# A change to a kernel

A Trainium2 kernel in raw Bass. Each change is traced through the code before it is run; then its result is given, and at the end why.

## The inputs

From the reference program:

~~~python
kernel_name = 'mk_flamingo_gated_d2_seqx_r4_d0e684'
~~~

The reference program's inputs, by name, type and shape:

~~~text
x: float32 [16, 100, 256]
ctx_1024: float32 [16, 361, 256]
g_xattn: float32 [2]
g_ffn: float32 [2]
L0_xattn_in_proj_weight: float32 [768, 256]
L0_xattn_in_proj_bias: float32 [768]
L0_xattn_out_proj_weight: float32 [256, 256]
L0_xattn_out_proj_bias: float32 [256]
L0_xattn_lambda_q1: float32 [8]
L0_xattn_lambda_k1: float32 [8]
L0_xattn_lambda_q2: float32 [8]
L0_xattn_lambda_k2: float32 [8]
L0_ffn_Wq: float32 [16, 16, 256]
L0_ffn_bq: float32 [16, 16]
L0_ffn_Wk: float32 [16, 16, 256]
L0_ffn_bk: float32 [16, 16]
L0_ffn_Wv: float32 [16, 16, 256]
L0_ffn_bv: float32 [16, 16]
L0_ffn_We: float32 [8, 256, 256]
L0_ffn_be: float32 [8, 256]
L0_ffn_Wsw: float32 [8, 256]
L0_ffn_bsw: float32 [8]
L0_ffn_gamma: float32 [256]
L0_ffn_beta: float32 [256]
L1_xattn_W: float32 [256, 512]
L1_xattn_b: float32 [256]
L1_ffn_Wr: float32 [256, 8]
L1_ffn_W1: float32 [8, 256, 384]
L1_ffn_W2: float32 [8, 384, 256]
L1_ffn_W3: float32 [8, 256, 384]
~~~

## The kernel

This version passes the check below. Parts that the changes do not touch are left out, as marked.

~~~python
from contextlib import ExitStack
import math
import concourse.bass as bass
from concourse import mybir
F32 = mybir.dt.float32
BF16 = mybir.dt.bfloat16
ALU = mybir.AluOpType
ACT = mybir.ActivationFunctionType
AX = mybir.AxisListType
B, T, D = 16, 100, 256
S = 361
H, HD = 16, 16
SUB = HD // 2
KC = D // 128
SC = 3
SP_ = SC * 128
SCALING = 1.0 / math.sqrt(SUB)
LAMBDA_INIT = 0.8 - 0.6 * math.exp(-0.3 * 0)
EPS = 1e-5
RING = 3
BRING = 4
K_PARTS = (0, 0, 0, 1, 1, 2)
Q_PARTS = (0, 1, 2, 0, 1, 0)
G = len(K_PARTS)
E = 8
CAP = int(1.2 * B * T / E)
# ... lines 27 to 29 left out
ROWS = 16 * G
def batch(off, i=None, stride=3):
    return (i, off, stride)
def later(n, d):
    return (n[0], n[1] + d, n[2])
def count(n, per, extra):
    return n[1] * per + extra if n[0] is None else n[0] * (n[2] * per) + (n[1] * per + extra)
def slot(n, ring=3):
    return n[1] % ring
# ... lines 39 to 41 left out
def uses_value(n, per, ring=None):
    return (uses(n, ring) + 1) * per
def exists(n, total=16):
    return n[0] is not None or 0 <= n[1] < total
def at(n, width=1):
    if n[0] is None:
        return slice(n[1] * width, n[1] * width + width)
    return bass.ds(n[0] * (n[2] * width) + n[1] * width, width)
def at_batch(tensor, n):
    return tensor[:, n[1], :] if n[0] is None else tensor[:, at(n), :].rearrange("p b d -> p (b d)")
def wait(eng, sem, value):
    if not isinstance(value, int) or value > 0:
        eng.wait_ge(sem, value)
def waits(eng, settled, *pairs):
    if all(isinstance(v, int) for _, v in pairs):
        for sem, value in pairs:
            wait(eng, sem, value)
        return
    values = [(sem, v if isinstance(v, int) else eng.snap(eng.to_reg(v))) for sem, v in pairs]
    eng.wait_ge(*settled)
    for sem, value in values:
        wait(eng, sem, value)
def schedule(eng, body, first, last, rolled=2, stride=3, turns=4):
    for n in range(first, rolled):
        body(batch(n, stride=stride))
    with eng.Fori(0, turns) as i:
        for u in range(stride):
            body(batch(rolled + u, i, stride))
    for n in range(rolled + stride * turns, last + 1):
        body(batch(n, stride=stride))
def cross_attention(nc, x, ctxT, w, X1, pooled, prefetch, prefetched, consts):
    with ExitStack() as ctx:
        sb = lambda name, shape, dt=F32: ctx.enter_context(nc.sbuf_tensor("a_" + name, shape, dt))
        ps = lambda name: ctx.enter_context(nc.psum_tensor("a_" + name, [128, 512], F32))
        sem = lambda name: nc.alloc_semaphore("a_" + name)
# ... lines 77 to 86 stand in the diff
        gate, tgate = sb("gate", [128, 1]), sb("tgate", [128, 1])
        coef = sb("coef", [128, 4, 4])
        xin = ring("xin", [T, D])
        ctxs = ring("ctx", [128, KC, S])
        Kst = ring("Kst", [ROWS + 2, H, SP_], BF16)
        Qst = ring("Qst", [ROWS + 2, H, 2 * T], BF16)
        V = ring("V", [128, SC, H, 32])
        mx = ring("mx", [T, 2 * H])
# ... lines 95 to 98 left out
        qf = sb("qf", [128, KC, 2, T])
# ... lines 100 to 102 left out
        mrow = [sb(f"mrow{a}", [H, 2, T], BF16) for a in range(2)]
        probs = [sb(f"probs{k}", [128, 4 * T]) for k in range(6)]
        O = sb("O", [128, 4, 2 * T])
# ... lines 106 to 115 stand in the diff
        kst_in = [sem(f"kst_in{s}") for s in range(RING)]
        qst_in = [sem(f"qst_in{s}") for s in range(RING)]
        mrow_in = [[sem(f"mrow_in{a}{s}") for s in range(RING)] for a in range(2)]
        ln_steps, rstd_ok, xn_ok = sem("ln_steps"), sem("rstd_ok"), sem("xn_ok")
        csum_ok = sem("csum_ok")
        qsplit, ksplit = sem("qsplit"), sem("ksplit")
        m_filled, m_reduced = sem("m_filled"), sem("m_reduced")
        e_filled, e_done = sem("e_filled"), sem("e_done")
        av_done, o_ok = sem("av_done"), sem("o_ok")
# ... lines 125 to 128 left out
        TURNS = [("f0", -1), ("f1", -1), ("p0", 2), ("p1", 2), ("p2", 2), ("f2", -1), ("p3", 2),
                 ("f3", -1), ("p4", 2), ("mA", 1), ("p5", 2), ("p6", 2), ("mB", 1)]
        NAMES = [u for u, _ in TURNS]
        filled = {u: sem("filled_" + u) for u in NAMES}
        taken = {u: sem("taken_" + u) for u in NAMES}
        bank = {u: pX[k % 2] for k, u in enumerate(NAMES)}
        def free_bank(eng, n, u):
            k = NAMES.index(u)
            before = [(n, *t) for t in TURNS[:k]][::-1] + [(later(n, -1), *t) for t in TURNS][::-1]
            for m, name, d in before:
# ... lines 139 to 159 stand in the diff
                nF, nM, nP, nL = later(n, -1), later(n, 1), later(n, 2), later(n, 3)
                if exists(nL):
                    load(nL)
                if exists(nF):
                    sp.dma_start(xres[slot(nF)][:], x[at(nF)]).then_inc(res_in[slot(nF)], 16)
# ... lines 165 to 171 left out
                if exists(nP):
                    waits(sp, loaded, (ksplit, count(nP, 4, 4)))
                    for g in range(G):
                        sp.dma_start(Kst[slot(nP)][16 * g:16 * g + 16, :, 0:S], kpart[:, K_PARTS[g]]).then_inc(kst_in[slot(nP)], 16)
                if exists(nM):
                    rows(nM, 1)
            def rows(n, a):
# ... lines 179 to 185 stand in the diff
                sp.dma_start(dst, src).then_inc(prefetched, 16)
            schedule(sp, body, 0, B, rolled=1)
            sp.wait_ge(part_ok, 2)
            sp.dma_start(pooled_dram, part[:]).then_inc(part_out, 16)
# ... lines 190 to 206 stand in the diff
                src = full[:].rearrange("p c s t -> p c (s t)") if full is qf else full[:]
                pool.tensor_copy(part[:, 0], src).then_inc(steps, 1)
                pool.wait_ge(steps, count(n, 4, 1))
                pool.tensor_tensor(rem[:], src, part[:, 0], ALU.subtract).then_inc(steps, 1)
                waits(pool, started, (steps, count(n, 4, 2)))
                pool.tensor_copy(part[:, 1], rem[:]).then_inc(steps, 1)
                pool.wait_ge(steps, count(n, 4, 3))
                pool.tensor_tensor(part[:, 2], rem[:], part[:, 1], ALU.subtract).then_inc(steps, 1)
            def body(n):
                nF, nP = later(n, -1), later(n, 2)
                if exists(nP):
# ... lines 218 to 223 stand in the diff
                    split(nP, qf, qrem, qpart, qsplit, taken["p1"], qst_in)
                    split(nP, kf, krem, kpart, ksplit, taken["p3"], kst_in)
            schedule(pool, body, -2, B)
        AT = dict(f0=0, f1=2, p0=3, p1=5, p2=7, f2=8, p3=9, f3=11, p4=12, mA=15, p5=16, p6=18, mB=24)
# ... lines 228 to 234 stand in the diff
                    return
                free_bank(pe, n, u)
# ... lines 237 to 271 left out
                elif u == "f3":
                    pe.wait_ge(taken["f2"], count(stage, 1, 1))
                    for c in range(KC):
                        mm = pe.matmul(X[0:T, 0:D], attnT[:, c, :], Wo[:, c, :], start=(c == 0), stop=(c == KC - 1))
# ... lines 276 to 281 stand in the diff
                for j in range(2):
                    h = 4 * q + 2 * half + j
                    mm = pe.matmul(pE[k % 2][:, 2 * T * j:2 * T * (j + 1)], Kst[slot(n)][:, h, 128 * c:128 * (c + 1)],
                                   Qst[slot(n)][:, h, :], start=True, stop=True)
                mm.then_inc(e_filled, 1)
            def m_tile(n, j):
# ... lines 288 to 305 stand in the diff
            def body(n):
                for k in range(24):
# ... lines 308 to 315 left out
                        if AT[u] == k:
                            use(n, u)
# ... lines 318 to 325 stand in the diff
                mm = pe.matmul(pM[0][0:B, 0:D], csum[:, c, :], W2[:, c, :], start=(c == 0), stop=(c == KC - 1))
# ... lines 327 to 333 stand in the diff
            dve.wait_ge(lam_exp, 1)
            dve.tensor_tensor(lam[:], lame[:, 1:2], lame[:, 0:1], ALU.subtract).then_inc(lam_ok, 1)
            dve.wait_ge(lam_ok, 1)
            dve.tensor_scalar(lam[:], lam[:], -LAMBDA_INIT, 1.0 - LAMBDA_INIT, ALU.add, ALU.mult).then_inc(lam_ok, 1)
            dve.memset(coef[:], 1.0 - LAMBDA_INIT).then_inc(coef_ok, 1)
            dve.wait_ge(lam_ok, 2)
            dve.wait_ge(coef_ok, 1)
            dve.tensor_scalar(coef[:, 1:4:2, :], coef[:, 1:4:2, :], 0.0, lam[:, 0:1], ALU.mult, ALU.add).then_inc(coef_ok, 1)
# ... lines 342 to 348 stand in the diff
                dve.bn_stats(stats[:], xin[s][:]).then_inc(ln_steps, 1)
                waits(dve, loaded, (ln_steps, count(n, 3, 1)))
# ... lines 351 to 357 left out
            def take(n, u):
# ... lines 359 to 363 left out
                if u == "p1":
                    wait(dve, qsplit, count(stage, 4, 0))
                    for s in range(2):
                        r = slice(64 * s, 64 * s + 64)
# ... lines 368 to 379 stand in the diff
                    if exists(m):
                        dve.wait_ge(mrow_in[a][slot(m)], uses_value(m, 32))
                    dve.tensor_scalar(mrow[a][:, 0, :], X[0:16, 0:T], -1.0, None, ALU.mult).then_inc(msplit[a], 1)
                    dve.wait_ge(msplit[a], count(stage, 1, 1))
                    dve.scalar_tensor_tensor(mrow[a][:, 1, :], X[0:16, 0:T], -1.0, mrow[a][:, 0, :], ALU.mult, ALU.subtract).then_inc(taken[u], 1)
# ... lines 385 to 396 left out
                elif u == "f3":
                    dve.wait_ge(resb_ok, count(stage, 1, 1))
                    dve.scalar_tensor_tensor(at_batch(X1, stage), X[0:T, 0:D], tgate[0:T, 0:1], xres[slot(stage)][:], ALU.mult, ALU.add).then_inc(taken[u], 1)
            def body(n):
                nM, nP = later(n, 1), later(n, 2)
# ... lines 402 to 421 stand in the diff
            dve.wait_ge(part_ok, 1)
# ... lines 423 to 428 stand in the diff
            act.wait_ge(weights_in, 16 * 7)
            def take(n, u):
                stage = later(n, dict(TURNS)[u])
# ... lines 432 to 435 left out
                if u == "p0":
                    wait(act, filled["p1"], count(stage, 1, 0))
                    act.activation(xnT[:].rearrange("p c t -> p (c t)"), X[:, 0:KC * T], ACT.Copy).then_inc(taken[u], 1)
                elif u in ("p2", "p3"):
                    m = int(u[1]) - 2
# ... lines 441 to 456 stand in the diff
                        if k >= 8 and k % 6 == 2:
                            sums_out(n, k // 6 - 1)
                        act.wait_ge(e_filled, count(n, 24, k + 1))
                        wait(act, av_done, count(n, 12, (k - 6) // 2 + 1))
# ... lines 461 to 479 stand in the diff
            for name, value in starts.items():
                pool.memset(c[name][:], value).then_inc(made, 1)
            pool.wait_ge(made, len(starts))
# ... lines 483 to 495 left out
            pool.tensor_copy(c["numbers"][:], whole[:]).then_inc(made, 1)
            pool.wait_ge(made, len(starts) + len(selects) + 2)
        @block.scalar
        def _(act):
            act.dma_start(c["tgates"][:], gates.partition_broadcast(128)).then_inc(gates_in, 16)
# ... lines 501 to 514 stand in the diff
    bslot = lambda n: slot(n, BRING)
    with ExitStack() as ctx:
        sb = lambda name, shape, dt=F32: ctx.enter_context(nc.sbuf_tensor("b_" + name, shape, dt))
        ps = lambda name: ctx.enter_context(nc.psum_tensor("b_" + name, [128, 512], F32))
        sem = lambda name: nc.alloc_semaphore("b_" + name)
        ring = lambda name, shape, dt=F32: [sb(f"{name}{s}", shape, dt) for s in range(BRING)]
        ident, identb, neg_half = consts["ident"], consts["identb"], consts["neg_half"]
        far_s, far_t = consts["far_s"], consts["far_t"]
        behind, floor = consts["behind"], consts["floor"]
        Wq, Wk, Wv, Wr, qkb, vb, rb = (W[n_] for n_ in ("wq", "wk", "wv", "wr", "qkb", "vb", "rb"))
        Kst = ring("Kst", [ROWS + 3, H, T], BF16)
        Qst = ring("Qst", [ROWS + 3, H, T], BF16)
        V = ring("V", [T, H, 32])
        mxr = ring("mxr", [T, H])
        mx = ring("mx", [T, H])
# ... lines 530 to 533 left out
        part = sb("part", [128, 3, 2 * KC, T], BF16)
        mrow, mrem = sb("mrow", [H, 3, T], BF16), sb("mrem", [H, T])
        probs = [sb(f"probs{k}", [T, 4 * T]) for k in range(4)]
        O = sb("O", [128, 4, T])
        expm = sb("expm", [T, H])
        later_sum, total = sb("later_sum", [T, H, HD + 1]), sb("total", [T, H, HD + 1])
# ... lines 540 to 546 stand in the diff
        ln_steps, rstd_ok, xn_ok = sem("ln_steps"), sem("rstd_ok"), sem("xn_ok")
        split_steps = sem("split_steps")
        m_filled, m_reduced, m_floored, m_steps = sem("m_filled"), sem("m_reduced"), sem("m_floored"), sem("m_steps")
        e_filled, e_done, av_done, o_ok = sem("e_filled"), sem("e_done"), sem("av_done"), sem("o_ok")
        expm_ok, f_steps, hid_kept = sem("expm_ok"), sem("f_steps"), sem("hid_kept")
        TURNS = [("f1", -1), ("f0", -1), ("p0", 3), ("p1", 3), ("mA", 1), ("f2", -1), ("p2", 3), ("f3", -1)]
        NAMES = [u for u, _ in TURNS]
        filled = {u: sem("filled_" + u) for u in NAMES}
        taken = {u: sem("taken_" + u) for u in NAMES}
        bank = {u: pX[k % 2] for k, u in enumerate(NAMES)}
        def free_bank(eng, n, u):
            k = NAMES.index(u)
            before = [(n, *t) for t in TURNS[:k]][::-1] + [(later(n, -1), *t) for t in TURNS][::-1]
            for m, name, d in before:
                if bank[name] is bank[u] and exists(later(m, d)):
                    wait(eng, taken[name], count(later(m, d), 1, 1))
                    return
        block = ctx.enter_context(nc.Block())
# ... lines 565 to 570 stand in the diff
                    waits(sp, loaded, (m_steps, count(nM, 3, 3)))
                    for r in range(3):
                        sp.dma_start(Qst[bslot(nM)][ROWS + r:ROWS + r + 1, :, :], mrow[:, r, :]).then_inc(mrow_in[bslot(nM)], 16)
                if exists(nP):
                    waits(sp, loaded, (e_filled, count(nP, 4, 4 * (1 - BRING))), (split_steps, count(nP, 4, 4)))
                    for g in range(G):
                        sp.dma_start(Qst[bslot(nP)][16 * g:16 * g + 16, :, :], part[:, Q_PARTS[g], 0:KC]).then_inc(qst_in[bslot(nP)], 16)
                        sp.dma_start(Kst[bslot(nP)][16 * g:16 * g + 16, :, :], part[:, K_PARTS[g], KC:2 * KC]).then_inc(kst_in[bslot(nP)], 16)
# ... lines 579 to 585 stand in the diff
                    pool.wait_ge(consts_ok, k)
                pool.memset(out, value).then_inc(consts_ok, 1)
            started = (consts_ok, len(inits))
            pool.wait_ge(*started)
            def body(n):
                nF, nP = later(n, -1), later(n, 3)
                if exists(nP):
                    pool.wait_ge(ln_steps, count(nP, 3, 3))
                    pool.tensor_tensor(rstd[:], ve[:], neg_half[0:T, :], ALU.pow).then_inc(rstd_ok, 1)
                if exists(nF):
                    waits(pool, started, (f_steps, count(nF, 4, 4)))
                    pool.tensor_copy(at_batch(HID, nF), hid[:]).then_inc(hid_kept, 1)
                if exists(nP):
                    for k in range(2):
                        pool.wait_ge(split_steps, count(nP, 4, 2 * k + 1))
                        out = part[:, 2] if k else rem[:]
                        pool.tensor_tensor(out, rem[:] if k else qk[:], part[:, k], ALU.subtract).then_inc(split_steps, 1)
            schedule(pool, body, -3, B, **run)
# ... lines 604 to 610 stand in the diff
                    return
                free_bank(pe, n, u)
# ... lines 613 to 645 left out
            def m_tile(n, k):
                if k == 0:
                    pe.wait_ge(qst_in[bslot(n)], uses_value(n, 16 * G))
                    pe.wait_ge(kst_in[bslot(n)], uses_value(n, 16 * G))
                wait(pe, m_reduced, count(n, 4, k - 1))
                pe.matmul(pM[k % 2][0:T, 0:4 * T], identb[0:T, 0:T], far_s[:], start=True, stop=True)
                for j in range(4):
                    mm = pe.matmul(pM[k % 2][0:T, T * j:T * (j + 1)], Qst[bslot(n)][0:ROWS, 4 * k + j, :],
# ... lines 654 to 659 stand in the diff
                pe.matmul(pE[k % 2][0:T, 0:4 * T], identb[0:T, 0:T], far_t[:], start=True, stop=True)
                for j in range(4):
# ... lines 662 to 674 left out
            def body(n):
                for step in ("m0 m1 f1 f0 m2 m3 p0 e0 p1 mA e1 f2 a0 p2 e2 a1 f3 e3 a2 a3").split():
                    k = int(step[1]) if step != "mA" else None
                    if step in NAMES:
                        use(n, step)
                    elif step[0] == "m":
                        if exists(later(n, 1)):
                            m_tile(later(n, 1), k)
                    elif exists(n):
                        (e_tile if step[0] == "e" else av)(n, k)
            schedule(pe, body, -3, B, **run)
        @block.vector
# ... lines 687 to 693 stand in the diff
                dve.bn_aggr(mv[:], stats[:]).then_inc(ln_steps, 1)
                dve.wait_ge(ln_steps, count(n, 3, 2))
# ... lines 696 to 744 left out
            def body(n):
                nM, nP = later(n, 1), later(n, 3)
# ... lines 747 to 770 left out
        def _(act):
# ... lines 772 to 793 left out
            def body(n):
                nF, nP = later(n, -1), later(n, 3)
# ... lines 796 to 833 left out
def running_count(dve, link, totals, bufs):
    a, b = bufs
    link(dve.memset(a[:, 0:1, :], 0.0))
    link(dve.tensor_copy(a[:, 1:B, :], totals[:, 0:B - 1, :]))
    for d in (1, 2, 4, 8):
# ... lines 839 to 845 stand in the diff
        ps = lambda name: ctx.enter_context(nc.psum_tensor("r_" + name, [128, 512], F32))
        sem = lambda name: nc.alloc_semaphore("r_" + name)
# ... lines 848 to 866 left out
        block = ctx.enter_context(nc.Block())
        @block.sync
        def _(sp):
            sp.dma_start(We[:], w["we"]).then_inc(we_in, 16)
            sp.dma_start(be[:].rearrange("p e d -> p (e d)"), w["be"].partition_broadcast(128)).then_inc(we_in, 16)
            sp.wait_ge(sent, 16 * B)
            ready = (sent, 16 * B)
            def body(n):
                nL = later(n, 2)
                if exists(nL, BLOCKS):
                    waits(sp, ready, (turned, count(nL, 1, -3)))
                    sp.dma_start(xs[slot(nL, 4)][:], table[at(nL, HALF), :]).then_inc(xs_in[slot(nL, 4)], 16)
                if exists(n, BLOCKS):
                    waits(sp, ready, (ys_ok, count(n, 1, 1)))
                    sp.dma_start(done_table[at(n, HALF), :], ys[slot(n, 2)][:]).then_inc(y_out[slot(n, 2)], 16)
            schedule(sp, body, **run)
            for h in range(2):
                sp.wait_ge(y_out[h], 16 * E)
        @block.scalar
        def _(act):
            act.wait_ge(diff_ok, 1)
            act.activation(expd[:], diff[:], ACT.Exp).then_inc(exp_ok, 1)
            def body(n):
                nL = later(n, 1)
                if exists(nL, BLOCKS):
                    act.wait_ge(turned, count(nL, 1, 1))
                    wait(act, y_ok, count(nL, 1, -1))
                    act.activation(xT[slot(nL, 2)][:].rearrange("p c t -> p (c t)"), pT[slot(nL, 2)][:, 0:KC * HALF], ACT.Copy).then_inc(xT_ok, 1)
            schedule(act, body, **run)
        @block.tensor
        def _(pe):
# ... lines 898 to 921 left out
        def _(dve):
# ... lines 923 to 952 left out
            def body(n):
                if exists(n, BLOCKS):
                    dve.wait_ge(y_ok, count(n, 1, 1))
                    m = later(n, -2)
                    if exists(m, BLOCKS):
                        dve.wait_ge(y_out[slot(m, 2)], uses_value(m, 16, 2))
                    e = uses(n, 2)
                    dve.tensor_tensor(ys[slot(n, 2)][:], pY[slot(n, 2)][0:HALF, 0:D],
                                      be[0:HALF].rearrange("p e f -> p (e f)")[:, bass.ds(e * D, D)], ALU.add).then_inc(ys_ok, 1)
            schedule(dve, body, **run)
# ... lines 963 to 969 stand in the diff
def middle(nc, W, X, EMB, HID, RL, weight_kept, pooled_dram, done_table, from_row, consts):
    with ExitStack() as ctx:
        sb = lambda name, shape, dt=F32: ctx.enter_context(nc.sbuf_tensor("m_" + name, shape, dt))
        ps = lambda name: ctx.enter_context(nc.psum_tensor("m_" + name, [128, 512], F32))
        sem = lambda name: nc.alloc_semaphore("m_" + name)
        pair = lambda make, name, *shape: [make(f"{name}{h}", *shape) for h in range(2)]
        tg, neg_half, ident = consts["tgates"], consts["neg_half"], consts["ident"]
# ... lines 977 to 987 left out
        STEPS = dict(A=4, B=5, D=4)
# ... lines 989 to 992 left out
        block = ctx.enter_context(nc.Block())
# ... lines 994 to 997 left out
        def _(sp):
            sp.dma_start(pooled[:].rearrange("p b d -> p (b d)"), pooled_dram.rearrange("b d -> (b d)").partition_broadcast(T)).then_inc(part_in, 16)
        @block.gpsimd
        def _(pool):
# ... lines 1002 to 1054 left out
            def body(n):
                turn(n, "C")
                turn(n, "R")
                multiply(n, "C")
                multiply(n, "R")
# ... lines 1060 to 1071 left out
            def body(n):
                turned_rows(n, "C")
                turned_rows(n, "R")
                m = at_stage(n, "R")
                if m:
                    waits(act, ready, (xn_ok["R"], count(m, 1, 1)))
                    act.activation(at_batch(EMB, m), xn["R"][slot(m, 2)][:], ACT.Copy).then_inc(kept, 1)
# ... lines 1079 to 1110 left out
                    step(m, "B", 1, lambda: dve.scalar_tensor_tensor(at_batch(X, m), temp[s][:], rstd["A"][s][:, 0:1], at_batch(X, m), ALU.mult, ALU.add))
# ... lines 1112 to 1153 left out
def second_mixture(nc, w, Ws, X, EMB, HID, RL, table, done_table, out, consts):
    U32, I32 = mybir.dt.uint32, mybir.dt.int32
    W13, W2s, ws_in, ws_value = Ws
    with ExitStack() as ctx:
        sb = lambda name, shape, dt=F32: ctx.enter_context(nc.sbuf_tensor("t_" + name, shape, dt))
        ps = lambda name: ctx.enter_context(nc.psum_tensor("t_" + name, [128, 512], F32))
        sem = lambda name: nc.alloc_semaphore("t_" + name)
# ... lines 1161 to 1165 left out
        work, masked, both, rank = (sb(n_, [T, B, E]) for n_ in ("work", "masked", "both", "rank"))
# ... lines 1167 to 1174 left out
        rows = [sb(f"rows{k}", [T, B], U32) for k in range(2)]
# ... lines 1176 to 1183 left out
        sent, summed, out_done = sem("sent"), sem("summed"), sem("out_done")
# ... lines 1185 to 1190 left out
        block = ctx.enter_context(nc.Block())
# ... lines 1192 to 1195 left out
            def body(n):
                nL, nY = later(n, 2), later(n, -1)
                if exists(nL, NB):
                    waits(sp, ready, (turned, count(nL, 1, -3)))
                    sp.dma_start(xs[slot(nL, 4)][:], table[at(nL, 128), :]).then_inc(xs_in[slot(nL, 4)], 16)
                if exists(nY, NB):
                    waits(sp, ready, (ys_ok, count(nY, 1, 1)))
                    sp.dma_start(done_table[at(nY, 128), :], ys[slot(nY, 2)][:]).then_inc(y_out[slot(nY, 2)], 16)
# ... lines 1204 to 1209 left out
        def _(pool):
            pool.wait_ge(rows_ok, 2)
            for b in range(B):
                for k in range(2):
                    pool.indirect_dma_start(table, bass.IndirectOffsetOnAxis(ap=rows[k][:, b:b + 1], axis=0), EMB[:, b, :], None,
                                            bounds_check=NB * 128 - 1, oob_is_err=False).then_inc(sent, 16)
            pool.wait_ge(sent, 16 * 2 * B)
            for h in range(2):
                pool.wait_ge(y_out[h], 16 * NB // 2)
            for b in range(B):
                for k, to in enumerate((HID, EMB)):
                    pool.indirect_dma_start(to[:, b, :], None, done_table, bass.IndirectOffsetOnAxis(ap=rows[k][:, b:b + 1], axis=0)).then_inc(got[b // 4], 16)
# ... lines 1222 to 1289 left out
        def _(dve):
# ... lines 1291 to 1329 left out
            def body(n):
# ... lines 1331 to 1337 left out
                if exists(nY, NB):
                    s, m = slot(nY, 2), later(nY, -2)
                    pairs = [(y_ok, count(nY, 1, 1))]
# ... lines 1341 to 1351 left out
def build(nc, a, out):
    with ExitStack() as ctx:
        sb = lambda name, shape, dt=F32: ctx.enter_context(nc.sbuf_tensor(name, shape, dt))
        dram = lambda name, shape: nc.dram_tensor(name, shape, F32, kind="Internal").ap()
        table0, done0 = dram("table0", [E * CAP, D]), dram("done0", [E * CAP, D])
        table1, done1 = dram("table1", [E1_BLOCKS * 128, D]), dram("done1", [E1_BLOCKS * 128, D])
        pooled_dram = dram("pooled_context", [B, D])
        X, EMB, HID = sb("X", [T, B, D]), sb("EMB", [T, B, D]), sb("HID", [T, B, D])
        RL, weight_kept = sb("RL", [T, B, E]), sb("weight_kept", [T, B])
        from_row = sb("from_row", [T, B], mybir.dt.uint32)
        W = {name: sb(name, shape) for name, shape in dict(
            b_wq=[128, KC, D], b_wk=[128, KC, D], b_wv=[128, KC, D], b_wr=[128, KC, E], b_qkb=[128, 2 * KC], b_vb=[128, D],
# ... lines 1364 to 1371 stand in the diff
            cross_attention(nc, a["x"], a["ctxT"], group("a_"), X, (W["m_w2"], W["m_b1"], pooled_dram), prefetch, prefetched, consts)
        W13, W2s = sb("W13", [128, E, 2, KC, HID2]), sb("W2s", [128, E, HID2 // 128, D])
        ws_in = nc.alloc_semaphore("ws_in")
        with nc.Block() as block:
            @block.sync
            def _(sp):
                sp.dma_start(W13[:], a["w13"]).then_inc(ws_in, 16)
# ... lines 1379 to 1385 stand in the diff
    import numpy as np
    i = {k: np.asarray(v) for k, v in inputs.items()}
# ... lines 1388 to 1390 left out
    def columns(v):
        return np.ascontiguousarray(v.reshape(-1, 128).T)
    win, bin_ = i["L0_xattn_in_proj_weight"], i["L0_xattn_in_proj_bias"]
    flat = lambda k: i["L0_ffn_" + k].reshape(D, D)
    W = i["L1_xattn_W"]
    up = np.stack([i["L1_ffn_W1"], i["L1_ffn_W3"]], axis=1)
    out = {
        "x": i["x"], "ctxT": i["ctx_1024"].reshape(B, S, KC, 128).transpose(0, 3, 2, 1),
# ... lines 1399 to 1406 stand in the diff
        "r_we": i["L0_ffn_We"].reshape(E, D, KC, 128).transpose(3, 0, 2, 1), "r_be": i["L0_ffn_be"].reshape(E * D),
        "m_w1": chunks(W[:, 0:D].T), "m_w2": chunks(W[:, D:].T), "m_wr2": chunks(i["L1_ffn_Wr"]), "m_b1": i["L1_xattn_b"],
# ... lines 1409 to 1423 left out
~~~

## The check

Each version is built for the chip and then run in the instruction-level simulator with its race detector on. The run must end, and the outputs must be finite and agree with the reference within bounds. A version can fail by a data race, a semaphore race, a deadlock, NaN or inf, wrong values, a read of memory that it has not written, or a refusal by the build. The simulator fills memory that was never written with NaN and refuses most reads of bytes that still belong to an earlier tile.

## Change 1, to the kernel above

~~~diff
--- before.py
+++ after.py
@@ -77,10 +77,12 @@
         ring = lambda name, shape, dt=F32: [sb(f"{name}{s}", shape, dt) for s in range(RING)]
         ident, neg_half = consts["ident"], consts["neg_half"]
         W2, b1, pooled_dram = pooled
+        summed = sb("summed", [128, S])
         csum, part = sb("csum", [128, KC, B]), sb("part", [B, D])
         Wq, Wk, Wv, Wo = (sb(n_, [128, KC, D]) for n_ in ("Wq", "Wk", "Wv", "Wo"))
         qb, kb = sb("qb", [128, KC]), sb("kb", [128, KC])
-        vb, ob = sb("vb", [128, D]), sb("ob", [128, D])
+        vb, ob = sb("vb", [128, KC]), sb("ob", [128, D])
+        vbs, both = sb("vbs", [128, KC, T]), sb("both", [128, 1])
         lamv = sb("lamv", [128, 4, SUB])
         lamp = sb("lamp", [128, 2, SUB])
         lamd, lame, lam = sb("lamd", [128, 2]), sb("lame", [128, 2]), sb("lam", [128, 1])
@@ -106,10 +108,13 @@
         rec, rc = sb("rec", [T, 2, 4, 4]), sb("rc", [T, 2, 4, 4])
         numer = sb("numer", [T, 2, 4, 4, HD])
         attn, attnT = sb("attn", [T, D]), sb("attnT", [128, KC, T])
-        pM, pE, pA, pX = ([ps(f"p{c}{s}") for s in range(2)] for c in "MEAX")
+        pM, pE, pX = ([ps(f"p{c}{s}") for s in range(k)] for c, k in (("M", 3), ("E", 2), ("X", 2)))
+        halves = ps("pA")[:].rearrange("p (s t) -> p s t", s=2)
+        pA = [halves[:, s, 0:2 * T] for s in range(2)]
         weights_in, gates_in, consts_ok = sem("weights_in"), sem("gates_in"), sem("consts_ok")
         lam_prod, lam_dot, lam_exp, lam_ok, coef_ok = (sem(n_) for n_ in ("lam_prod", "lam_dot", "lam_exp", "lam_ok", "coef_ok"))
-        tgate_ok, ob_ok = sem("tgate_ok"), sem("ob_ok")
+        tgate_ok, vbs_ok, bias_ps, ob_ok = (sem(n_) for n_ in ("tgate_ok", "vbs_ok", "bias_ps", "ob_ok"))
+        ones_in, v_init = sem("ones_in"), sem("v_init")
         x_in = [sem(f"x_in{s}") for s in range(RING)]
         ctx_in = [sem(f"ctx_in{s}") for s in range(RING)]
         res_in = [sem(f"res_in{s}") for s in range(RING)]
@@ -139,21 +144,26 @@
                 if bank[name] is bank[u] and exists(later(m, d)):
                     wait(eng, taken[name], count(later(m, d), 1, 1))
                     return
+        def m_bank(n, j):
+            return (32 * n[1] + j) % 3
         block = ctx.enter_context(nc.Block())
         @block.sync
         def _(sp):
             loaded = (weights_in, 16 * 7)
-            for dst, name in ((Wq, "wq"), (Wk, "wk"), (Wv, "wv"), (Wo, "wo"), (qb, "qb"), (kb, "kb")):
+            sp.dma_start(xin[0][:], x[0:1]).then_inc(x_in[0], 16)
+            for dst, name in ((Wq, "wq"), (qb, "qb"), (Wk, "wk"), (kb, "kb")):
                 sp.dma_start(dst[:], w[name]).then_inc(weights_in, 16)
-            sp.dma_start(vb[:], w["vb"].partition_broadcast(128)).then_inc(weights_in, 16)
-            sp.dma_start(ob[:], w["ob"].partition_broadcast(128)).then_inc(gates_in, 16)
-            for k in range(4):
-                sp.dma_start(lamv[:, k, :], w["lam"][k].partition_broadcast(128)).then_inc(gates_in, 16)
-            sp.dma_start(gate[:], w["gate"].partition_broadcast(128)).then_inc(gates_in, 16)
+            sp.dma_start(ctxs[0][:], ctxT[0:1]).then_inc(ctx_in[0], 16)
+            for dst, name in ((Wv, "wv"), (Wo, "wo"), (vb, "vb")):
+                sp.dma_start(dst[:], w[name]).then_inc(weights_in, 16)
+            sp.wait_ge(consts["made"], consts["made_value"])
+            sp.wait_ge(consts_ok, RING)
+            for s in range(RING):
+                sp.dma_start(Kst[s][ROWS:ROWS + 2, :, 0:S], consts["onesb"][0:2 * H, :]).then_inc(ones_in, 16)
             def load(n):
                 waits(sp, loaded, (xn_ok, count(n, 1, 1 - RING)))
                 waits(sp, loaded, (filled["p6"], count(n, 1, 1 - RING)))
-                waits(sp, loaded, (csum_ok, count(n, 1, 1 - RING)))
+                waits(sp, loaded, (csum_ok, count(n, 2, 2 * (1 - RING))))
                 sp.dma_start(xin[slot(n)][:], x[at(n)]).then_inc(x_in[slot(n)], 16)
                 sp.dma_start(ctxs[slot(n)][:], ctxT[at(n)]).then_inc(ctx_in[slot(n)], 16)
             def body(n):
@@ -179,7 +189,6 @@
                 waits(sp, loaded, (taken["m" + "AB"[a]], count(n, 1, 1)))
                 for r in range(2):
                     sp.dma_start(Qst[slot(n)][ROWS + r:ROWS + r + 1, 8 * a:8 * a + 8, :], mrow[a][:, r, :]).then_inc(mrow_in[a][slot(n)], 16)
-            load(batch(0))
             for n in (-2, -1):
                 body(batch(n))
             for dst, src in prefetch:
@@ -190,17 +199,10 @@
             sp.wait_ge(part_out, 16)
         @block.gpsimd
         def _(pool):
-            zeros = [Kst[s][:, :, S:SP_] for s in range(RING)] + [V[s][:] for s in range(RING)] + [qf[:]]
-            ones = [Kst[s][ROWS:ROWS + 2, :, 0:S] for s in range(RING)]
-            ones += [V[s][0:r, c, :, HD:HD + 1] for s in range(RING) for c, r in enumerate((128, 128, S - 256))]
-            for k, part in enumerate(zeros + ones):
-                if k:
-                    pool.wait_ge(consts_ok, k)
-                pool.memset(part, 0.0 if k < len(zeros) else 1.0).then_inc(consts_ok, 1)
-            started = (tgate_ok, 1)
+            for s in range(RING):
+                pool.memset(Kst[s][:, :, S:SP_], 0.0).then_inc(consts_ok, 1)
+            started = (consts_ok, RING)
             pool.wait_ge(*started)
-            pool.tensor_scalar(ob[:], ob[:], tgate[:, 0:1], None, ALU.mult).then_inc(ob_ok, 1)
-            pool.wait_ge(ob_ok, 1)
             def split(n, full, rem, part, steps, ready, sent):
                 m = later(n, -1)
                 waits(pool, started, (ready, count(n, 1, 1)), *([(sent[slot(m)], uses_value(m, 16 * G))] if exists(m) else []))
@@ -218,6 +220,8 @@
                     pool.wait_ge(ln_steps, count(nP, 3, 3))
                     pool.tensor_tensor(rstd[:], ve[:], neg_half[0:T, :], ALU.pow).then_inc(rstd_ok, 1)
                 if exists(nF):
+                    if nF[0] is None and nF[1] == 0:
+                        pool.wait_ge(ob_ok, 2)
                     pool.wait_ge(res_in[slot(nF)], uses_value(nF, 16))
                     pool.tensor_tensor(xres[slot(nF)][:], xres[slot(nF)][:], ob[0:T, :], ALU.add).then_inc(resb_ok, 1)
                 if exists(nP):
@@ -228,7 +232,6 @@
         @block.tensor
         def _(pe):
             pe.wait_ge(weights_in, 16 * 7)
-            pe.wait_ge(consts_ok, 19)
             def use(n, u):
                 stage = later(n, dict(TURNS)[u])
                 if not exists(stage):
@@ -276,6 +279,10 @@
                 mm.then_inc(filled[u], 1)
             def e_tile(n, k):
                 q, c, half = k // 6, k % 6 // 2, k % 2
+                if n[0] is None and n[1] == k == 0:
+                    pe.wait_ge(consts_ok, RING)
+                    pe.wait_ge(ones_in, 16 * RING)
+                    pe.wait_ge(ob_ok, 1)
                 if k in (0, 12):
                     pe.wait_ge(mrow_in[k // 12][slot(n)], uses_value(n, 32))
                 wait(pe, e_done, count(n, 24, k - 1))
@@ -288,18 +295,20 @@
                 if j == 0:
                     pe.wait_ge(qst_in[slot(n)], uses_value(n, 16 * G))
                     pe.wait_ge(kst_in[slot(n)], uses_value(n, 16 * G))
-                wait(pe, m_reduced, count(n, 32, j - 1))
-                pe.matmul(pM[j % 2][0:T, 0:S], Qst[slot(n)][0:ROWS, j // 2, T * (j % 2):T * (j % 2 + 1)],
+                wait(pe, m_reduced, count(n, 32, j - 2))
+                pe.matmul(pM[m_bank(n, j)][0:T, 0:S], Qst[slot(n)][0:ROWS, j // 2, T * (j % 2):T * (j % 2 + 1)],
                           Kst[slot(n)][0:ROWS, j // 2, 0:S], start=True, stop=True).then_inc(m_filled, 1)
             def av(n, g):
                 q, c = g // 3, g % 3
                 if g == 0:
                     pe.wait_ge(taken["p6"], count(n, 1, 1))
+                    if n[0] is None and n[1] == 0:
+                        pe.wait_ge(v_init, 6)
                 if c == 0:
                     wait(pe, o_ok, count(n, 4, q - 1))
                 pe.wait_ge(e_done, count(n, 24, 2 * g + 2))
                 for j in range(4):
-                    mm = pe.matmul(pA[q % 2][32 * j:32 * j + 32, 0:2 * T], V[slot(n)][:, c, 4 * q + j, :],
+                    mm = pe.matmul(pA[q % 2][32 * j:32 * j + 32, :], V[slot(n)][:, c, 4 * q + j, :],
                                    probs[(2 * g + j // 2) % 6][:, 2 * T * (j % 2):2 * T * (j % 2 + 1)],
                                    start=(c == 0), stop=(c == SC - 1))
                 mm.then_inc(av_done, 1)
@@ -318,8 +327,13 @@
                 if exists(n):
                     av(n, 11)
                 use(n, "mB")
-            schedule(pe, body, -2, B)
-            pe.wait_ge(csum_ok, B)
+            body(batch(-2))
+            pe.wait_ge(vbs_ok, 1)
+            for c in range(KC):
+                mm = pe.matmul(pE[0][0:T, 0:D], vbs[:, c, :], Wo[:, c, :], start=(c == 0), stop=(c == KC - 1))
+            mm.then_inc(bias_ps, 1)
+            schedule(pe, body, -1, B)
+            pe.wait_ge(csum_ok, 2 * B)
             pe.wait_ge(prefetched, 16 * len(prefetch))
             pe.wait_ge(m_reduced, 32 * B)
             for c in range(KC):
@@ -327,7 +341,14 @@
             mm.then_inc(part_ps, 1)
         @block.vector
         def _(dve):
-            dve.wait_ge(gates_in, 16 * 6)
+            for s in range(RING):
+                dve.memset(V[s][:], 0.0).then_inc(v_init, 1)
+            dve.wait_ge(v_init, RING)
+            for s in range(RING):
+                dve.memset(V[s][:, 0:2, :, HD:HD + 1], 1.0).then_inc(v_init, 1)
+                dve.memset(V[s][0:S - 256, 2, :, HD:HD + 1], 1.0)
+            dve.memset(qf[:], 0.0)
+            dve.wait_ge(gates_in, 16 * 3)
             dve.tensor_tensor(lamp[:], lamv[:, 0:4:2, :], lamv[:, 1:4:2, :], ALU.mult).then_inc(lam_prod, 1)
             dve.wait_ge(lam_prod, 1)
             dve.tensor_reduce(lamd[:], lamp[:], AX.X, ALU.add).then_inc(lam_dot, 1)
@@ -342,7 +363,9 @@
             dve.wait_ge(coef_ok, 2)
             loaded = (weights_in, 16 * 7)
             dve.wait_ge(*loaded)
-            dve.wait_ge(consts_ok, 19)
+            dve.tensor_scalar(both[:], lam[:], 1.0 - LAMBDA_INIT, None, ALU.add).then_inc(coef_ok, 1)
+            dve.wait_ge(coef_ok, 3)
+            dve.tensor_scalar(vbs[:], vb[:].unsqueeze(2).broadcast_to([128, KC, T]), both[:, 0:1], None, ALU.mult).then_inc(vbs_ok, 1)
             def norm(n):
                 s = slot(n)
                 dve.wait_ge(x_in[s], uses_value(n, 16))
@@ -368,12 +391,6 @@
                         ins = dve.tensor_tensor(qf[r, :, s, :], X[r, 0:2 * T].rearrange("p (c t) -> p c t", c=KC),
                                                 qb[r, :].unsqueeze(2).broadcast_to([64, KC, T]), ALU.add)
                     ins.then_inc(taken[u], 1)
-                elif u in ("p4", "p5", "p6"):
-                    k = int(u[1]) - 4
-                    r = min(128, S - 128 * k)
-                    wait(dve, av_done, count(stage, 12, 12 * (1 - RING)))
-                    dve.tensor_tensor(V[slot(stage)][0:r, k, :, 0:HD], X[0:r, 0:D].rearrange("p (h d) -> p h d", h=H),
-                                      vb[0:r, :].rearrange("p (h d) -> p h d", h=H), ALU.add).then_inc(taken[u], 1)
                 elif u in ("mA", "mB"):
                     a = "AB".index(u[1])
                     m = later(stage, -1)
@@ -402,20 +419,23 @@
                 if exists(nP):
                     norm(nP)
                 for k in range(25):
-                    for u in ("f0", "f1", "p1", "f3", "p4", "mA", "p5", "p6", "mB"):
+                    for u in ("f0", "f1", "p1", "f3", "mA", "mB"):
                         if AT[u] == k - 1:
                             take(n, u)
                     if k == 1 and exists(nP):
                         norm_end(nP)
-                    if k == 10 and exists(nP):
-                        dve.wait_ge(ctx_in[slot(nP)], uses_value(nP, 16))
-                        dve.tensor_reduce(csum[:, :, at(nP)], ctxs[slot(nP)][:], AX.X, ALU.add).then_inc(csum_ok, 1)
                     if k < 24 and exists(nM):
                         for j in range(4 * k // 3, 4 * (k + 1) // 3):
                             dve.wait_ge(m_filled, count(nM, 32, j + 1))
-                            dve.tensor_reduce(mx[slot(nM)][:, j:j + 1], pM[j % 2][0:T, 0:S], AX.X, ALU.max).then_inc(m_reduced, 1)
+                            dve.tensor_reduce(mx[slot(nM)][:, j:j + 1], pM[m_bank(nM, j)][0:T, 0:S], AX.X, ALU.max).then_inc(m_reduced, 1)
                 take(n, "mB")
-            schedule(dve, body, -2, B)
+            body(batch(-2))
+            dve.wait_ge(bias_ps, 1)
+            dve.tensor_tensor(ob[0:T], ob[0:T], pE[0][0:T, 0:D], ALU.add).then_inc(ob_ok, 1)
+            dve.wait_ge(ob_ok, 1)
+            dve.wait_ge(tgate_ok, 1)
+            dve.tensor_scalar(ob[0:T], ob[0:T], tgate[0:T, 0:1], None, ALU.mult).then_inc(ob_ok, 1)
+            schedule(dve, body, -1, B)
             dve.wait_ge(part_ps, 1)
             dve.wait_ge(prefetched, 16 * len(prefetch))
             dve.scalar_tensor_tensor(part[:], pM[0][0:B, 0:D], 1.0 / S, b1[0:B, :], ALU.mult, ALU.add).then_inc(part_ok, 1)
@@ -423,6 +443,9 @@
             dve.tensor_scalar(part[:], part[:], consts["tgates"][0:B, 1:2], None, ALU.mult).then_inc(part_ok, 1)
         @block.scalar
         def _(act):
+            act.dma_start(lamv[:].rearrange("p k d -> p (k d)"), w["lam"].partition_broadcast(128)).then_inc(gates_in, 16)
+            act.dma_start(gate[:], w["gate"].partition_broadcast(128)).then_inc(gates_in, 16)
+            act.dma_start(ob[:], w["ob"].partition_broadcast(128)).then_inc(gates_in, 16)
             act.wait_ge(lam_dot, 1)
             act.activation(lame[:], lamd[:], ACT.Exp).then_inc(lam_exp, 1)
             act.activation(tgate[:], gate[:], ACT.Tanh).then_inc(tgate_ok, 1)
@@ -441,16 +464,28 @@
                     wait(act, ksplit, count(stage, 4, 0))
                     ins = act.activation(kf[:, m, :], X[:, 0:S], ACT.Identity, bias=kb[:, m:m + 1])
                     ins.then_inc(taken[u], 1)
+                elif u in ("p4", "p5", "p6"):
+                    k = int(u[1]) - 4
+                    r = min(128, S - 128 * k)
+                    wait(act, av_done, count(stage, 12, 12 * (1 - RING)))
+                    if stage[0] is None and stage[1] < RING:
+                        act.wait_ge(v_init, RING)
+                    act.activation(V[slot(stage)][0:r, k, :, 0:HD], X[0:r, 0:D].rearrange("p (h d) -> p h d", h=H), ACT.Copy).then_inc(taken[u], 1)
                 elif u == "f2":
                     wait(act, filled["f3"], count(stage, 1, 0))
                     act.activation(attnT[:].rearrange("p c t -> p (c t)"), X[:, 0:KC * T], ACT.Copy).then_inc(taken[u], 1)
+            started = (tgate_ok, 1)
+            def sum_context(n):
+                for c in range(KC):
+                    waits(act, started, (ctx_in[slot(n)], uses_value(n, 16)), (csum_ok, count(n, 2, c)))
+                    act.activation(summed[:], ctxs[slot(n)][:, c, :], ACT.Copy, accum_out=csum[:, c, at(n)]).then_inc(csum_ok, 1)
             def sums_out(n, q):
                 act.wait_ge(av_done, count(n, 12, 3 * q + 3))
                 wait(act, filled["f0" if q < 2 else "f1"], count(n, 1, 0))
-                act.activation(O[:, q, :], pA[q % 2][:, 0:2 * T], ACT.Copy).then_inc(o_ok, 1)
+                act.activation(O[:, q, :], pA[q % 2], ACT.Copy).then_inc(o_ok, 1)
             def body(n):
                 for k in range(24):
-                    for u in ("p0", "p2", "p3", "f2"):
+                    for u in ("p0", "p2", "p3", "f2", "p4", "p5", "p6"):
                         if AT[u] == k - 1:
                             take(n, u)
                     if exists(n):
@@ -461,19 +496,30 @@
                         act.activation(probs[k % 6][:], pE[k % 2][:, 0:4 * T], ACT.Exp, scale=SCALING).then_inc(e_done, 1)
                 if exists(n):
                     sums_out(n, 3)
+                if exists(later(n, 2)):
+                    sum_context(later(n, 2))
             schedule(act, body, -2, B)
-def constants(nc, ctx, gates, tables):
+            act.wait_ge(csum_ok, 2 * B)
+def zeroed(tables, zero):
+    pairs = []
+    for table in tables:
+        rows = table.rearrange("(p k) d -> p (k d)", p=128)
+        for a in range(0, rows.shape[1], zero.shape[1]):
+            b = min(a + zero.shape[1], rows.shape[1])
+            pairs.append((rows[:, a:b], zero[:, 0:b - a]))
+    return pairs
+def constants(nc, ctx, gates):
     sb = lambda name, shape, dt=F32: ctx.enter_context(nc.sbuf_tensor("c_" + name, shape, dt))
     made = nc.alloc_semaphore("c_made")
-    c = dict(ident=sb("ident", [128, 128]), identb=sb("identb", [128, 128], BF16), neg_half=sb("neg_half", [128, 1]),
+    c = dict(onesb=sb("onesb", [3 * H, S], BF16), ident=sb("ident", [128, 128]), identb=sb("identb", [128, 128], BF16), neg_half=sb("neg_half", [128, 1]),
              far_s=sb("far_s", [T, 4 * T], BF16), far_t=sb("far_t", [T, 4 * T], BF16), behind=sb("behind", [T, T]),
              before=sb("before", [T, T]), ones=sb("ones", [T, T]), floor=sb("floor", [128, 1]),
              numbers=sb("numbers", [T, E1_BLOCKS]), zero=sb("zero", [128, 1024]), tgates=sb("tgates", [128, 4]))
     whole = sb("whole", [T, E1_BLOCKS], mybir.dt.int32)
+    starts = dict(ident=0.0, identb=0.0, neg_half=-0.5, far_s=0.0, far_t=0.0, behind=1.0, before=1.0, ones=1.0, floor=0.0, zero=0.0, onesb=1.0)
     gates_in, gates_ok = nc.alloc_semaphore("c_gates_in"), nc.alloc_semaphore("c_gates_ok")
-    c["tables_zero"] = nc.alloc_semaphore("c_tables_zero")
+    c["made"], c["made_value"] = made, len(starts)
     FAR = -1.0e30
-    starts = dict(ident=0.0, identb=0.0, neg_half=-0.5, far_s=0.0, far_t=0.0, behind=1.0, before=1.0, ones=1.0, floor=0.0, zero=0.0)
     with nc.Block() as block:
         @block.gpsimd
         def _(pool):
@@ -501,14 +547,6 @@
             act.wait_ge(gates_in, 16)
             act.activation(c["tgates"][:], c["tgates"][:], ACT.Tanh).then_inc(gates_ok, 1)
             act.wait_ge(gates_ok, 1)
-        @block.sync
-        def _(sp):
-            sp.wait_ge(made, len(starts))
-            for table in tables:
-                rows = table.rearrange("(p k) d -> p (k d)", p=128)
-                for a in range(0, rows.shape[1], 1024):
-                    b = min(a + 1024, rows.shape[1])
-                    sp.dma_start(rows[:, a:b], c["zero"][:, 0:b - a]).then_inc(c["tables_zero"], 16)
     return c
 def self_attention(nc, W, X1, EMB, HID, RL, consts):
     run = dict(rolled=2, stride=BRING, turns=2)
@@ -540,7 +578,7 @@
         rec = sb("rec", [T, H])
         hid, hidT = sb("hid", [T, D]), sb("hidT", [128, KC, T])
         pM, pE, pA, pX = ([ps(f"p{c}{s}") for s in range(2)] for c in "MEAX")
-        consts_ok = sem("consts_ok")
+        consts_ok, ones_in = sem("consts_ok"), sem("ones_in")
         qst_in = [sem(f"qst_in{s}") for s in range(BRING)]
         kst_in = [sem(f"kst_in{s}") for s in range(BRING)]
         mrow_in = [sem(f"mrow_in{s}") for s in range(BRING)]
@@ -565,6 +603,8 @@
         @block.sync
         def _(sp):
             loaded = (W["in"], W["in_value"])
+            for s in range(BRING):
+                sp.dma_start(Kst[s][ROWS:ROWS + 3, :, :], consts["onesb"][:, 0:T]).then_inc(ones_in, 16)
             def body(n):
                 nM, nP = later(n, 1), later(n, 3)
                 if exists(nM):
@@ -579,7 +619,7 @@
             schedule(sp, body, -3, B, **run)
         @block.gpsimd
         def _(pool):
-            inits = [(Kst[s][ROWS:ROWS + 3, :, :], 1.0) for s in range(BRING)] + [(V[s][:], 0.0) for s in range(BRING)]
+            inits = [(V[s][:], 0.0) for s in range(BRING)]
             inits += [(V[s][:, :, HD:HD + 1], 1.0) for s in range(BRING)]
             for k, (out, value) in enumerate(inits):
                 if k:
@@ -604,7 +644,7 @@
         @block.tensor
         def _(pe):
             pe.wait_ge(W["in"], W["in_value"])
-            pe.wait_ge(consts_ok, 3 * BRING)
+            pe.wait_ge(consts_ok, 2 * BRING)
             def use(n, u):
                 stage = later(n, dict(TURNS)[u])
                 if not exists(stage):
@@ -654,6 +694,8 @@
                                    Kst[bslot(n)][0:ROWS, 4 * k + j, :], start=False, stop=True, skip_group_check=True)
                 mm.then_inc(m_filled, 1)
             def e_tile(n, k):
+                if n[0] is None and n[1] == k == 0:
+                    pe.wait_ge(ones_in, 16 * BRING)
                 if k == 0:
                     pe.wait_ge(mrow_in[bslot(n)], uses_value(n, 48))
                 wait(pe, e_done, count(n, 4, k - 1))
@@ -687,7 +729,7 @@
         def _(dve):
             loaded = (W["in"], W["in_value"])
             dve.wait_ge(*loaded)
-            dve.wait_ge(consts_ok, 3 * BRING)
+            dve.wait_ge(consts_ok, 2 * BRING)
             def norm(n):
                 dve.bn_stats(stats[:], at_batch(X1, n)).then_inc(ln_steps, 1)
                 waits(dve, loaded, (ln_steps, count(n, 3, 1)))
@@ -839,7 +881,7 @@
         link(dve.tensor_copy(b[:, 0:d, :], a[:, 0:d, :]))
         link(dve.tensor_tensor(b[:, d:B, :], a[:, d:B, :], a[:, 0:B - d, :], ALU.add))
         a, b = b, a
-def first_mixture(nc, w, EMB, HID, RL, table, done_table, weight_kept, from_row, consts):
+def first_mixture(nc, w, EMB, HID, RL, table, done_table, weight_kept, from_row, tables_zero, consts):
     U32 = mybir.dt.uint32
     with ExitStack() as ctx:
         sb = lambda name, shape, dt=F32: ctx.enter_context(nc.sbuf_tensor("r_" + name, shape, dt))
@@ -963,7 +1005,7 @@
         @block.gpsimd
         def _(pool):
             pool.wait_ge(rows_ok, 1)
-            pool.wait_ge(consts["tables_zero"], consts["tables_zero_value"])
+            pool.wait_ge(*tables_zero)
             for b in range(B):
                 pool.indirect_dma_start(table, bass.IndirectOffsetOnAxis(ap=to_row[:, b:b + 1], axis=0), HID[:, b, :], None,
                                         bounds_check=E * CAP - 1, oob_is_err=False).then_inc(sent, 16)
@@ -1364,8 +1406,8 @@
             b_rb=[128, E], m_w1=[128, KC, D], m_w2=[128, KC, D], m_wr2=[128, KC, E], m_b1=[128, D], m_gamma=[128, D], m_beta=[128, D]).items()}
         prefetch = [(t[:], a[name] if len(a[name].shape) > 1 else a[name].partition_broadcast(128)) for name, t in W.items()]
         prefetched = nc.alloc_semaphore("prefetched")
-        consts = constants(nc, ctx, a["gates"], (table0, table1))
-        consts["tables_zero_value"] = 16 * (4 + 8)
+        consts = constants(nc, ctx, a["gates"])
+        prefetch += zeroed((table0, table1), consts["zero"])
         group = lambda prefix, of=a: {k[len(prefix):]: v for k, v in of.items() if k.startswith(prefix)}
         loaded = {"in": prefetched, "in_value": 16 * len(prefetch)}
         with nc.cleanup_on_exit():
@@ -1379,7 +1421,7 @@
                 sp.dma_start(W2s[:], a["w2s"]).then_inc(ws_in, 16)
         with nc.cleanup_on_exit():
             self_attention(nc, dict(group("b_", W), **loaded), X, EMB, HID, RL, consts)
-        first_mixture(nc, group("r_"), EMB, HID, RL, table0, done0, weight_kept, from_row, consts)
+        first_mixture(nc, group("r_"), EMB, HID, RL, table0, done0, weight_kept, from_row, (prefetched, 16 * len(prefetch)), consts)
         middle(nc, dict(group("m_", W), **loaded), X, EMB, HID, RL, weight_kept, pooled_dram, done0, from_row, consts)
         second_mixture(nc, None, (W13, W2s, ws_in, 32), X, EMB, HID, RL, table1, done1, out, consts)
 def arrays_of(inputs):
@@ -1399,8 +1441,8 @@
         "gates": np.concatenate([i["g_xattn"], i["g_ffn"]]),
         "a_wq": chunks(win[0:D][order].T), "a_wk": chunks(win[D:2 * D][order].T), "a_wv": chunks(win[2 * D:].T),
         "a_wo": chunks(i["L0_xattn_out_proj_weight"].T), "a_qb": columns(bin_[0:D][order]), "a_kb": columns(bin_[D:2 * D][order]),
-        "a_vb": bin_[2 * D:], "a_ob": i["L0_xattn_out_proj_bias"], "a_gate": i["g_xattn"][0:1],
-        "a_lam": np.stack([i["L0_xattn_lambda_" + k] for k in ("q1", "k1", "q2", "k2")]),
+        "a_vb": columns(bin_[2 * D:]), "a_ob": i["L0_xattn_out_proj_bias"], "a_gate": i["g_xattn"][0:1],
+        "a_lam": np.stack([i["L0_xattn_lambda_" + k] for k in ("q1", "k1", "q2", "k2")]).reshape(-1),
         "b_wq": chunks(flat("Wq")[order].T), "b_wk": chunks(flat("Wk")[order].T), "b_wv": chunks(flat("Wv").T),
         "b_wr": chunks(i["L0_ffn_Wsw"].T), "b_qkb": columns(np.concatenate([i["L0_ffn_bq"].reshape(D)[order], i["L0_ffn_bk"].reshape(D)[order]])),
         "b_vb": i["L0_ffn_bv"].reshape(D), "b_rb": i["L0_ffn_bsw"],
~~~

### Trace

1. Hunks, in order.
 - Attention buffers: `summed`, `vbs`, `both` are new. `vb` becomes [128, KC].
 - PSUM: `pM` gets 3 banks, `pE` and `pX` 2 each. `pA` becomes two column halves of one tensor.
 - Semaphores: `vbs_ok`, `bias_ps`, `ones_in`, `v_init` are new.
 - Sync: first loads come earlier, and ones rows arrive by DMA. `csum_ok` counts two per batch.
 - Pool: only the `Kst` tail memsets stay, and the `ob` product goes.
 - PE: `m_bank`, a bias matmul into `pE[0]`, and new first-trip waits.
 - Vector: V and `qf` memsets, `vbs`, `ob` updates. V evacuation and the context sum leave.
 - Scalar: constant DMAs, V evacuation, `sum_context`.
 - Constants: `onesb`; table zeroing moves to `prefetch`.
 - Self-attention: ones by DMA, `consts_ok` 2*BRING.
 - First mixture waits on `prefetched`. Host arrays follow the new layouts.

2. PSUM space: 3 + 2 + 2 + 1 = 8 banks of 2 KiB. `halves` is [128, 2, 256] fp32, and each `pA[s]` takes 200 of its 256 columns. It fits.

3. Start-up loads. `weights_in` gets 4 + 3 = 7 DMAs, matching `16 * 7`. `gates_in` gets three from the scalar queue, matching `16 * 3`. `xin[0]` and `ctxs[0]` are loaded once, since `load(batch(0))` is gone and body(-2) loads nL = 1. The counts agree.

4. Ones rows. `Kst[s][ROWS:ROWS+2, :, 0:S]` holds 2*16*361 elements, and `onesb[0:32, :]` holds 32*361. The pool memset covers columns S:SP_, disjoint from them. `m_tile` reads rows 0:ROWS only. The first full-row reader, `e_tile(0,0)`, has `pe.wait_ge(consts_ok, RING)` and `pe.wait_ge(ones_in, 16 * RING)`. In self-attention 3*16*T matches `onesb[:, 0:T]`, and `pe.wait_ge(ones_in, 16 * BRING)` precedes its first reader. `onesb` is one of the 11 `starts`; `made_value` is 11.

5. V. Are the zero memsets ordered before scalar writes? For stages 0 to 2 `act.wait_ge(v_init, RING)` stands before the copy. The ones columns are disjoint from 0:HD. The memset of V[s][0:105, 2] has no increment; V[0]'s is followed by V[1]'s increment, and `pe.wait_ge(v_init, 6)` covers it on VectorE's strict FIFO. V[2]'s is followed by long chains of vector increments before batch 2 is read. Reuse: stage n+2 waits `av_done` 12(n+2)-24 = 12n, so batch n-1 has been read. Scalar takes p4, p5, p6 at k = 13, 17, 19, after PE fills them at 12, 16, 18, so no cycle shows.

6. Bias algebra. `lam` is (e1-e0-LAMBDA_INIT)(1-LAMBDA_INIT), the negative coefficient; adding 1-LAMBDA_INIT gives the sum of both coefficients, the weight on a constant V bias. `vbs` times Wo lands in `pE[0][0:T, 0:D]`. `dve.wait_ge(bias_ps, 1)` guards the read, and `pe.wait_ge(ob_ok, 1)` guards the first `e_tile`. The gate product follows `tgate_ok` and `ob_ok` 1; the pool waits for 2. Lines between `numer` and `attn` are left out, so a nonlinearity there cannot be checked.

7. `m_bank`. Tile index 32n+j modulo 3; in the rolled loop the turn adds 96i, which is 0 modulo 3. The wait `m_reduced` at 32n+j-2 covers tile j-3, the bank's last user. For n=0, j=3: value 1, tile 0 reduced. For n=15, j=31: 509, tile 508 reduced. The banks are safe, and the final pooled matmul waits `32 * B`.

8. Context sums. `summed` is rewritten only after `csum_ok` reaches 2n+c, every earlier sum. `load(n)` waits 2n-4, which is batch n-3 finished; scalar does that at the end of body(n-5). PE and scalar both wait `2 * B`. This closes.

9. Table zeroing. `prefetch += zeroed(...)` precedes `loaded`, so `in_value` includes the 12 added DMAs. The source `zero` is made before `sp.wait_ge(consts["made"], ...)` passes. The first scatter waits the full `prefetched` value. Table1 is used later still.

10. The shared `pA` bank. For q = 0, PE av(0..2) write columns 0:200 in all four quadrants. `start` at c == 0 of q = 1 clears the whole bank's bits, but group q = 0 has already been issued to its end, so no sum is lost. Could the scalar read of half 0 meet the PE write of half 1? PE at av(3) has `wait(pe, o_ok, count(n, 4, q - 1))`, which at n=0, q=1 is 0: no wait. Its other wait is `pe.wait_ge(e_done, count(n, 24, 2 * g + 2))` = 8.

11. Scalar side. Exps k = 0..7 bring `e_done` to 8. At k = 8, before its exp, it runs `sums_out(n, 0)`, after `av_done` 3, reading `pA[0]`. Nothing makes av(3) wait for that read, and `e_done` = 8 is reached just before it. PE position lines are left out, but nothing scalar does after `sums_out(n,0)` is required by av(3)'s printed waits. Would `e_tile` force it? The exp of k = 8 follows `sums_out`; an e_tile(k=10) placed before av(3) would wait `e_done` 9 and order them. But the printed `av(n, 11)` stands after the 24 tiles, and exp k=10 waits `av_done` at (10-6)//2+1 = 3, fitting av(g) near k = 2g+2, so av(3) near k = 8 with `e_done` at most 8.

12. Middle and last: q=2 waits `o_ok` 4n+1, the read of half 0 by q=0, while `sums_out(n,1)` reads half 1. q=3 behaves likewise against q=2. At the next batch, av(0) waits `o_ok` 4n+3 in the new terms, leaving `sums_out(n,3)` possibly unfinished. With two banks these overlaps were on different banks. Now they share one bank and all four quadrants. The Trainium skill's PSUM page says a TensorE write and a ScalarE read in one bank and quadrant collide even at disjoint columns, and nothing arbitrates.

13. Weighing: the other rearrangements close on printed waits. The overlap of `sums_out(n, 0)` with av(3) recurs each batch, unordered and likely in time as well. Doubt remains whether the check judges by bank or by bytes, since the bytes are disjoint. The forecast is a PSUM bank conflict between PE and scalar on `pA`.

Verdict before the run: it fails with a data race (chance of passing: 40 in 100).

### Result

The version failed with a data race.

~~~text
PsumBankConflict: PSUM bank conflict (core 0): Activation READ(a_pA) and the earlier PE WRITE(a_pA) both use PSUM bank 7, partitions 0-31, and nothing orders them: the earlier instruction is PE instruction #122 and engine Activation is only synchronized with PE instructions through #114.
Prior Instruction I-956 :  PE Matmult wait:S[a_e_done]>=8 out=[dt.float32@a_pA_set+256:[[512, 32], [1, 200]]] in=[dt.float32@a_probs0_set:[[400, 128], [1, 200]], dt.float32@a_V0_set+128:[[1536, 128], [1, 32]]] start_tensor_calc=True stop_tensor_calc=False tile_size=(128, 32) tile_position=(0, 0) 
Current Instruction I-4128 : ACT Activation wait:S[a_av_done]>=3 out=[dt.float32@a_O_set:[[800, 128], [1, 200]]] in=[dt.float32@a_pA_set:[[512, 128], [1, 200]], 0, 1, 0] func=ActivationFunctionType.Copy  update:S[a_o_ok]++1
~~~

## Trying a fix

Steps 10 to 12 found it: PE #122 is the first matmul of av(3), writing `pA` at column 256 after `e_done` 8, while the scalar read after `av_done` 3 covers PE only through #114. Every group must wait for the previous group's read, `o_ok` 4n+q.

~~~diff
--- before.py
+++ after.py
@@ -306,5 +306,5 @@
                         pe.wait_ge(v_init, 6)
                 if c == 0:
-                    wait(pe, o_ok, count(n, 4, q - 1))
+                    wait(pe, o_ok, count(n, 4, q))
                 pe.wait_ge(e_done, count(n, 24, 2 * g + 2))
                 for j in range(4):
~~~

The wait puts av(3), av(6), av(9) and the next batch's av(0) behind the scalar read before each. Those reads need `av_done` 3, 6, 9 or 12 of their batch, all issued earlier by PE, so no cycle shows; av(3) likely stands near k = 8, after the fill of p2 that scalar takes first. What remains is a fault hidden so far, such as a left-out step that breaks the bias algebra. Chance of passing: 85 in 100.

The patched version passed the check.

The run confirms that the wait closes the bank conflict and that no second fault fails the check; the patched version was not run on a chip. The patch cures the fault and gives up the overlap of a new group with the copy-out before it. At av(0) the wait adds no order, as `e_done` 24n + 2 already supplied it. The place of av(3) near k = 8 was guessed from left-out lines.

## Why change 1 failed

The deciding rule is in the message and in the Trainium skill's PSUM page: a TensorE write and a ScalarE read on one bank and quadrant collide even at disjoint columns. Before the change, `pA` was two tensors in separate banks, so `q - 1` was enough.

A chip would be harmed whenever the accesses overlap in time: the page reports `PSUM_COLLISION` and mostly wrong data for the reader. That overlap on a chip is not run.

The trace in hindsight. The forecast was right, and steps 10 and 11 decided it.

One part of step 12 is false: "leaving `sums_out(n,3)` possibly unfinished". The next batch's av(0) also waits `e_done` 24(n + 1) + 2, and those exps follow the previous batch's `sums_out(n, 3)` on scalar's FIFO, so that boundary was ordered without the patch. The q = 2 and q = 3 boundaries were open as stated: `e_done` 24n + 14 and 24n + 20 are reached just before the reads at k = 14 and 20.

Step 11's placement of av(3) rested on left-out lines; the message confirms the absence of a tie. The doubt in step 13, bank or bytes, is settled: the check names the bank and partitions 0-31, though the bytes are disjoint. Step 6's doubt about a nonlinearity in left-out lines did not show in the patched version, whose outputs agreed with the reference within bounds.

To carry over. When two PSUM buffers used in turn by TensorE and ScalarE are packed into one bank on the same quadrants, recheck the writer's wait: a lag of one group that was safe across two banks can leave a read and a write unordered in one bank and quadrant.
